# A change to a kernel

A Trainium2 kernel in Tile. Each change is traced through the code before it is run; then its result is given, and at the end why.

## The inputs

The reference program's inputs, by name, type and shape:

~~~text
x: float32 [1250, 512]
src: int32 [40000]
dst: int32 [40000]
L0_gnn_W_self: float32 [512, 512]
L0_gnn_W_neigh: float32 [512, 512]
L0_gnn_b: float32 [512]
L0_ffn_Wr_sp: float32 [512, 8]
L0_ffn_br_sp: float32 [8]
L0_ffn_Wr_fq: float32 [512, 8]
L0_ffn_br_fq: float32 [8]
L0_ffn_Ws1: float32 [512, 256]
L0_ffn_bs1: float32 [256]
L0_ffn_Ws2: float32 [256, 512]
L0_ffn_bs2: float32 [512]
L0_ffn_W1_sp: float32 [8, 512, 256]
L0_ffn_b1_sp: float32 [8, 256]
L0_ffn_W2_sp: float32 [8, 256, 512]
L0_ffn_b2_sp: float32 [8, 512]
L0_ffn_W1_fq: float32 [8, 512, 256]
L0_ffn_b1_fq: float32 [8, 256]
L0_ffn_W2_fq: float32 [8, 256, 512]
L0_ffn_b2_fq: float32 [8, 512]
L1_gnn_Wk: float32 [512, 256]
L1_gnn_bk: float32 [256]
L1_gnn_Wq: float32 [512, 256]
L1_gnn_bq: float32 [256]
L1_gnn_Wv: float32 [512, 256]
L1_gnn_bv: float32 [256]
L1_gnn_Wa: float32 [256, 512]
L1_gnn_ba: float32 [512]
L1_gnn_Wf: float32 [512, 512]
L1_gnn_bf: float32 [512]
L1_ffn_W_gate: float32 [512, 8]
L1_ffn_b_gate: float32 [8]
L1_ffn_W_thr: float32 [512, 1]
L1_ffn_b_thr: float32 [1]
L1_ffn_W_exp: float32 [8, 512, 512]
L1_ffn_b_exp: float32 [8, 512]
~~~

## The kernel

This version passes the check below. Parts that the changes do not touch are left out, as marked.

~~~python
from contextlib import ExitStack
import concourse.bass as bass
import concourse.tile as tile
from concourse import mybir
from concourse.bass import ds
from concourse.masks import make_identity
from concourse._compat import with_exitstack
FP = mybir.dt.float32
FR = mybir.dt.float32r
HP = mybir.dt.float16
I32 = mybir.dt.int32
U16 = mybir.dt.uint16
AF = mybir.ActivationFunctionType
OP = mybir.AluOpType
AX = mybir.AxisListType
PE = mybir.EngineType.PE
ACT = mybir.EngineType.Activation
DVE = mybir.EngineType.DVE
N = 1250
D = 512
E = 8
H = 8
DK = 32
NE = 40000
TP = 125
NT = N // TP
KD = D // 128
S = 2 * NT
OV = 2 * E
NB = OV + 16 + 2 * E
SE = E - 2
XB, XS = NT, 5
EPS = 1e-5
BANK = 512
NU = 5
NP = 1256
# ... lines 37 to 48 stand in the diff
    nc = tc.nc
    PS = bass.MemoryType.PSUM
    const = ctx.enter_context(tc.tile_pool(name="const", bufs=1))
    persist = ctx.enter_context(tc.tile_pool(name="persist", bufs=1))
    dram = ctx.enter_context(tc.tile_pool(name="dram", bufs=1, space=bass.MemoryType.DRAM))
    stage = ctx.enter_context(tc.tile_pool(name="stage", bufs=2))
    small = ctx.enter_context(tc.tile_pool(name="small", bufs=3))
    xnp = ctx.enter_context(tc.tile_pool(name="xnp", bufs=2))
    def tok(i):
        return slice(i * TP, (i + 1) * TP)
    def wide(i):
        return slice(i * TP, i * TP + 128)
    def split(hi, lo, src, engine=nc.vector):
        nc.scalar.copy(hi, src)
        return engine.tensor_tensor(lo, src, hi.bitcast(FP), OP.subtract)
    def fill(s, *parts):
        at, shapes = 0, []
        for m in parts:
            k, c = m.shape[0] // 128, m.shape[1]
            nc.sync.dma_start(s[:, at:at + k * c].rearrange("p (k c) -> p k c", k=k),
                              m.rearrange("(k p) c -> p k c", p=128))
            shapes.append((at, k, c))
            at += k * c
        return s, shapes
    def fetch(stage, *parts):
        return fill(stage.tile([128, KD * D], FP, name="ws", tag="ws"), *parts)
    def halves(fetched, which, dst, by_pool=False):
        s, shapes = fetched
        at, k, c = shapes[which]
        split(*dst, s[:, at:at + k * c].rearrange("p (k c) -> p k c", k=k), nc.gpsimd if by_pool else nc.vector)
        return dst
    def mm3(ps, lhs, rhs, start=True, stop=True):
        n = len(lhs)
        for q, ((lh, ll), (rh, rl)) in enumerate(zip(lhs, rhs)):
# ... lines 83 to 86 left out
    ident = const.tile([128, 128], FP, name="ident")
    make_identity(nc, ident)
    eps = const.tile([TP, 1], FP, name="eps")
    nc.gpsimd.memset(eps, EPS)
    identr = const.tile([128, 128], FR, name="identr")
    nc.vector.tensor_copy(identr, ident)
    x = persist.tile([TP, NT, D], FP, name="x")
    kept = const.tile([TP, NT, 2], FP, name="kept")
    big = [persist.tile([128, KD * D], FR, name=f"big{q}") for q in range(4)]
# ... lines 96 to 106 left out
    zeros = const.tile([128, D // 2], FP, name="zeros")
    nc.vector.memset(zeros, 0.0)
    def clear(q):
        b = OV + 4 * q
        nc.sync.dma_start(Ysd[b * 128:(b + 4) * 128, :].rearrange("(p b) (h c) -> p (b h) c", p=128, h=2),
                          zeros[:, None, :].to_broadcast([128, 8, D // 2]))
    CLEARED = [0, 1, 2, 3, 8, 9, 10]
# ... lines 114 to 122 left out
    nc.gpsimd.iota(e_i, pattern=[[1, E]], base=0, channel_multiplier=0)
# ... lines 124 to 130 left out
    def scales(mv, i=None):
        both = small.tile([TP, 2], FP, name="both") if i is None else kept[:, i, :]
        rstd, shift = both[:, 0:1], both[:, 1:2]
# ... lines 134 to 136 left out
    def stats(i, keep=False):
        return scales(sums(i)[0], i if keep else None)
    def normed(i, scales, by_vector=False, pool=None):
        xn = (pool or xnp).tile([TP, D], FP, name="xn")
        if by_vector:
            nc.vector.tensor_scalar(xn, x[:, i, :], scales[0], scales[1], op0=OP.mult, op1=OP.add)
            return xn
        nc.scalar.activation(xn, x[:, i, :], AF.Identity, bias=scales[1], scale=scales[0])
        return xn
    def transposed(hi, lo, src, psum):
        pt = psum.tile([128, KD, TP], FP, name="pt", tag="sm")
# ... lines 148 to 150 left out
    def rows126(pool, n):
        rows = [pool.tile([TP + 1, D], FR, name=f"xr{q}") for q in range(n)]
        for t in rows:
            nc.gpsimd.memset(t[96:].bitcast(FP), 0.0)
        return rows
    def brought(rows, src):
        r = rows[0]
        rows.append(rows.pop(0))
        nc.sync.dma_start(r[:TP].bitcast(FP), src)
        return r
    def features(r, psum):
        pt = psum.tile([128, KD, TP + 1], FR, name="ptr", tag="sm")
        for k in range(KD):
            nc.tensor.transpose(pt[:, k, :], r[:, k * 128:(k + 1) * 128], identr[:TP + 1, :TP + 1])
        return pt[:, :, :TP].bitcast(FP)
    def spread(i, rows, xt, psum):
        xn = normed(i, stats(i))
        if rows is not None:
            r = brought(rows, xn)
        nc.sync.dma_start(xnd[tok(i), :], xn)
        yield
        if rows is None:
            r = psum.tile([128, KD, TP], FP, name="pt", tag="sm")
            for k in range(KD):
                nc.tensor.transpose(r[:, k, :], xn[:, k * 128:(k + 1) * 128], ident[:TP, :TP])
            (nc.scalar.copy if i < NT - 1 else nc.vector.tensor_copy)(xt, r)
        else:
            nc.vector.tensor_copy(xt, features(r, psum))
        yield
        yield from routed(i, xt, psum)
    def routed(i, xt, psum):
        p = sm(psum, "plg")
# ... lines 183 to 185 left out
        q = slice(2 * i, 2 * i + 2)
        w = [TP, 2, E]
        nc.vector.tensor_tensor(lgt[:, q], p[:TP, :2 * E].rearrange("p (s e) -> p s e", s=2), br, OP.add)
        nc.vector.tensor_reduce(gate[:, q], lgt[:, q], AX.X, OP.max)
        nc.vector.tensor_tensor(dif[:, q], lgt[:, q], gate[:, q, None].to_broadcast(w), OP.subtract)
        nc.vector.tensor_scalar(lgt[:, q], dif[:, q], 0.0, -float(E), op0=OP.is_equal, op1=OP.mult)
        nc.vector.tensor_tensor(lgt[:, q], lgt[:, q], e_i[:, None, :].to_broadcast(w), OP.add)
        nc.vector.tensor_reduce(gate[:, q], lgt[:, q], AX.X, OP.min)
        nc.vector.tensor_tensor(O[:, i].rearrange("p (s e) -> p s e", s=2), lgt[:, q],
                                gate[:, q, None].to_broadcast(w), OP.is_equal)
        yield
    turned_last = []
    def turned(xg, xs, psum):
        pts = [psum.tile([128, KD, 128], FR, name="ptx", tag="sm") for b in range(2)]
        for b, pt in enumerate(pts):
            for k in range(KD):
                nc.tensor.transpose(pt[:, k, :], xg[:, b, k * 128:(k + 1) * 128], identr)
        for b, pt in enumerate(pts):
            r = split(*(t[:, :, b * 128:(b + 1) * 128] for t in xs), pt.bitcast(FP))
        turned_last[:] = [r.ins]
# ... lines 206 to 245 stand in the diff
    nc.sync.dma_start(b_gnn0, a["L0_gnn_b"][None, :].to_broadcast([TP, D]))
    nc.sync.dma_start(xnd[N:, :].rearrange("p (h c) -> p h c", h=2), zeros[:NU * 256 - N, None, :].to_broadcast([NU * 256 - N, 2, D // 2]))
    CTd = dram.tile([NT, TP, N], U16, name="CTd")
# ... lines 249 to 299 stand in the diff
            l = rot.tile([128, KD, 128], FR, name="xl")
            for t in (h, l):
                nc.gpsimd.memset(t[:, :, TP:].bitcast(FP), 0.0)
            transposed(h[:, :, :TP], l[:, :, :TP], xn, pss)
            return [(h[:, k, :], l[:, k, :]) for k in range(KD)]
        ws, ahead = [whole(0), whole(2)], {}
        def matrix(q):
            for k in range(KD):
# ... lines 308 to 315 stand in the diff
                for z, (l, r) in enumerate(((0, 0), (0, 1), (1, 0))):
                    nc.tensor.matmul(p, ahead[i][k][l], w[r][:, k, :], start=k + z == 0, stop=k + z == KD + 1)
                    if k + z < KD + 1:
# ... lines 319 to 346 stand in the diff
            nc.sync.dma_start(xg.bitcast(FP), xnd[u * 256:(u + 1) * 256, :].rearrange("(b p) c -> p b c", p=128))
            return xg
        def unit_ready(u, units):
            if u == 0:
                return turned(units[0], small_pair(3, KD), pss)
            return turned(units[1], [t.rearrange("p b (h c) -> p (b h) c", h=2) for t in units[:2]], pss)
        def router_constants():
            room = fetched[0][0][:TP, 2 * BANK:]
            cols_i = room[:, :128].bitcast(I32)
            nc.gpsimd.iota(cols_i, pattern=[[1, 128]], base=0, channel_multiplier=0)
            cols = room[:, 128:256]
            nc.vector.tensor_copy(cols, cols_i)
            ones, below = (room[:, 256 + 64 * q:256 + 64 * (q + 1)].bitcast(HP)[:, :TP] for q in range(2))
            nc.gpsimd.memset(ones, 1.0)
            nc.gpsimd.affine_select(below, ones, pattern=[[1, TP]], compare_op=OP.is_gt, fill=0.0,
                                    base=0, channel_multiplier=-1)
            tri = room[:, 384:640].rearrange("p (e f) -> p e f", e=2 * E)
            nc.gpsimd.memset(tri, 1.0)
            nc.gpsimd.affine_select(tri, tri, pattern=[[1, 2 * E], [-1, 2 * E]], compare_op=OP.is_ge, fill=0.0,
                                    base=0, channel_multiplier=0)
            node_i = room[:, 640:640 + S].bitcast(I32)
            nc.gpsimd.iota(node_i, pattern=[[TP, NT], [0, 2]], base=0, channel_multiplier=1)
            node = room[:, 680:680 + S // 2].bitcast(HP)
            nc.vector.tensor_copy(node, node_i)
            return cols_i, cols, ones, below, tri, node
        def prefetched():
# ... lines 373 to 380 stand in the diff
            nc.vector.reciprocal(rdeg, rdeg)
            nc.gpsimd.tensor_tensor(x[:, j, :], x[:, j, :], b_gnn0, OP.add)
# ... lines 383 to 427 stand in the diff
                        ct = ctp.tile([TP, N], U16, name="ct")
                        degs = small.tile([TP, 3], FP, name="degs")
                        nc.vector.memset(degs, 0.0)
                        for b, i0 in enumerate(range(0, NT, 4)):
                            ni = min(4, NT - i0)
                            pt = psct.tile([128, 4, 126], FR, name="ptc")
                            for i in range(ni):
                                nc.tensor.transpose(pt[:, i, :], C[:, i0 + i, wide(j)], identr[:126, :126])
                            nc.scalar.activation(
                                ct[:, i0 * TP:(i0 + ni) * TP].rearrange("p (i q) -> p i q", q=TP),
                                pt[:TP, :ni, :TP].bitcast(FP), AF.Copy, accum_out=degs[:, b:b + 1])
                        nc.sync.dma_start(CTd[j], ct)
                        deg = small.tile([TP, 1], FP, name="deg")
                        nc.vector.tensor_reduce(deg, degs, AX.X, OP.add)
                        pa = sm(pss, "pa")
                        for i in range(NT):
                            for q, xw in enumerate((XWh, XWl)):
                                nc.tensor.matmul(pa, C[:TP, i, wide(j)], xw[:, i, :],
                                                 start=(i + q == 0), stop=(i + q == NT))
                            if i in (3, 7) and j > 1:
                                next(parts[j - 2])
                            if i in (1, 5) and j == NT - 1:
                                early_xs.append(unit_ready(len(early_xs), units))
                            if i == NT - 1 and j == NT - 1:
                                next(parts[j - 1])
                        parts.append(finish(j, pa[:TP], deg, rows if j < NT - 2 else None))
                        if j < NT - 1:
                            next(parts[j])
                        if j == NT - 3:
                            units, early_xs = [unit_rows(u) for u in range(3)], []
                        if j == NT - 2:
                            units.append(unit_rows(3))
        with cond.Else():
# ... lines 461 to 489 stand in the diff
                                             start=(c == 0), stop=(c == EC - 1))
                    flat = pc.rearrange("p b c -> p (b c)")[:, :N]
                    ct = cp.tile([TP, N], U16, name="sct")
                    nc.vector.tensor_copy(ct, flat)
                    nc.sync.dma_start(CTd[j], ct)
                    deg = small.tile([TP, 1], FP, name="sdeg")
                    nc.vector.tensor_reduce(deg, ct, AX.X, OP.add)
                    pa = sm(pss, "spa")
                    for i in range(NT):
                        pt = sm(pss, "sptc")
                        both = xnp.tile([TP, D], FP, name="both", tag="xn")
                        cf, ci_ = both[:, :TP], both[:, 128:128 + TP]
                        nc.vector.tensor_copy(cf, ct[:, tok(i)])
                        nc.tensor.transpose(pt[:TP, :TP], cf, ident[:TP, :TP])
                        nc.vector.tensor_copy(ci_, pt[:TP, :TP])
# ... lines 505 to 519 stand in the diff
        n = sum(r.shape[0] for r in rows)
        s = xnp.tile([n, D], FP, name="stk", tag="xn")
        at = 0
        for r in rows:
            nc.sync.dma_start(s[at:at + r.shape[0]], r)
            at += r.shape[0]
        t = pool.tile([96, D], FR, name=name)
        nc.vector.memset(t.bitcast(FP), 0.0)
        for q in (0, 64):
            nc.scalar.copy(t[q:q + n], s)
        nc.vector.tensor_tensor(t[32:32 + n], s, t[:n].bitcast(FP), OP.subtract)
        return t
    def stacked_gates(pool, G, n, psum, name):
        t = pool.tile([96, NP], FR, name=name)
        nc.gpsimd.memset(t.bitcast(FP), 0.0)
        for i0 in range(0, NT, 4):
            ni = min(4, NT - i0)
            pt = psum.tile([128, BANK], FP, name="ptg", tag="sm")
            for i in range(ni):
                nc.tensor.transpose(pt[:n, tok(i)], G[:, i0 + i, :], ident[:TP, :TP])
            src, c = pt[:n, :ni * TP], slice(i0 * TP, (i0 + ni) * TP)
            for q in range(2):
                nc.scalar.copy(t[32 * q:32 * q + n, c], src)
            nc.vector.tensor_tensor(t[64:64 + n, c], src, t[:n, c].bitcast(FP), OP.subtract)
# ... lines 544 to 546 left out
    bp = bctx.enter_context(tc.tile_pool(name="bp", bufs=1))
    pss = psctx.enter_context(tc.tile_pool(name="bps", bufs=8, space=PS))
    with ExitStack() as ph:
        stage2 = ph.enter_context(tc.tile_pool(name="bstage", bufs=2))
        stages = [stage2, stage2, stage, stage]
        ep = ph.enter_context(tc.tile_pool(name="ep", bufs=2))
        b1 = bp.tile([128, 2 * E + 1, 2], FP, name="b1")
        nc.sync.dma_start(b1.rearrange("p e m -> p (e m)"), a["b1_cols"])
        list_i = bp.tile([128, NB], I32, name="list_i")
        regs2 = bp.tile([1, 9], I32, name="regs2")
        hsh, hsl = (bp.tile([128, 2, NU * 256], FR, name=n) for n in ("hsh", "hsl"))
        def rows_of(cols):
            xg = room_for_rows()
            for q in range(2):
                nc.gpsimd.indirect_dma_start(xg[:, q, :].bitcast(FP), None, xnd[:, :],
                                             bass.IndirectOffsetOnAxis(ap=cols[:, q:q + 1], axis=0))
            return xg
        def new_turned(xg):
            return turned(xg, [ep.tile([128, KD, 256], FR, name=f"xs{q}", tag=f"xs{q}") for q in range(2)], pss)
        def pair(pool):
            return [pool.tile([128, 2, D], FR, name=n, tag=n) for n in ("wh1", "wl1")]
        def first_product(xs, w1, bias, h=None, lo=nc.vector, ms=range(2)):
# ... lines 569 to 579 left out
        def second_product(h, w2, dst, in_two=False):
# ... lines 581 to 605 left out
        fp = fr.enter_context(tc.tile_pool(name="fp", bufs=1))
# ... lines 607 to 623 left out
        with tc.high_priority():
# ... lines 625 to 653 left out
            first = fp.tile([TP, 2, S], FP, name="first")
# ... lines 655 to 702 left out
        def of_any(ex, st):
            bias = ep.tile([128, 2], FP, name="bias", tag="bias")
# ... lines 705 to 708 left out
        why = dict(min_val=0, skip_runtime_bounds_check_because="clamped above")
# ... lines 710 to 727 left out
        def first(z):
# ... lines 729 to 733 left out
        with tc.For_i(1, n_ov, 1) as k:
            ex = nc.values_load(regs2[0:1, ds(k + 1, 1)], engines=SPe, max_val=2 * E - 1, **why)
            f, bias = of_any(ex, stage)
# ... lines 737 to 777 left out
    THIRDS = [(0, 500, 4), (500, 500, 4), (1000, 250, 2)]
# ... lines 779 to 785 left out
    def queries(t, pr):
        c0, n, _ = THIRDS[t]
# ... lines 788 to 795 left out
    with ExitStack() as fr:
        f2 = fr.enter_context(tc.tile_pool(name="df2", bufs=3, side="right"))
        fp = fr.enter_context(tc.tile_pool(name="dfp", bufs=1, side="right"))
# ... lines 799 to 806 left out
        ready, parts, last = {}, {}, []
# ... lines 808 to 821 left out
        def normal(i):
            with tc.issue_after(last[0]):
                rstd, shift = scales(parts[i])
# ... lines 825 to 829 left out
        def queries_keys(t, q, m):
            c0, n, _ = THIRDS[t]
            w = COLS[t]
            c = slice(c0, c0 + n)
            dst = (Qd, Kd)[q]
# ... lines 835 to 838 left out
            hi, lo = (f2.tile([128, 500], FR, name=nm)[:, :n] for nm in ("qh", "ql"))
# ... lines 840 to 888 left out
    gc = gctx.enter_context(tc.tile_pool(name="gc", bufs=1, side="right"))
    e1 = octx.enter_context(tc.tile_pool(name="de1", bufs=1, side="right"))
    e2 = octx.enter_context(tc.tile_pool(name="de2", bufs=2, side="right"))
    psc = lctx.enter_context(tc.tile_pool(name="dpsc", bufs=3, space=PS))
    pso = lctx.enter_context(tc.tile_pool(name="dpso", bufs=2, space=PS))
    def counts(t, j):
        c0, n, _ = THIRDS[t]
# ... lines 896 to 898 left out
    steps = [(t, pr, j) for t in range(3) for pr in range(H // 2) for j in range(NT)]
# ... lines 900 to 902 left out
    def part(w, f, k):
        src = f[0][:, k * D:(k + 1) * D]
# ... lines 905 to 911 left out
    def score(s):
        t, pr, j = steps[s]
        c0, n, _ = THIRDS[t]
# ... lines 915 to 968 left out
    def out_a(t, f, bank):
# ... lines 970 to 980 left out
        hi, lo = (o[:, f, :n] for o in o1[t])
# ... lines 982 to 999 left out
    def prepared_gates():
# ... lines 1001 to 1013 left out
        ints = gc.tile([TP, 128], I32, name="gints")
        nc.gpsimd.iota(ints, pattern=[[1, 128]], base=0, channel_multiplier=0)
        g["cols"] = gc.tile([TP, 128], FP, name="gcols")
        nc.vector.tensor_copy(g["cols"], ints)
# ... lines 1018 to 1022 left out
        nc.gpsimd.iota(nint, pattern=[[TP, NT]], base=0, channel_multiplier=1)
        g["node"] = gc.tile([TP, NT], HP, name="gnode")
        nc.vector.tensor_copy(g["node"], nint)
        g["ones"], g["below"] = (gc.tile([TP, TP], HP, name=f"g{n}") for n in ("ones", "below"))
        nc.gpsimd.memset(g["ones"], 1.0)
        nc.gpsimd.affine_select(g["below"], g["ones"], pattern=[[1, TP]], compare_op=OP.is_gt, fill=0.0,
                                base=0, channel_multiplier=-1)
        g["tri"] = gc.tile([1, SE, SE], FP, name="gtri")
        nc.gpsimd.memset(g["tri"], 1.0)
        nc.gpsimd.affine_select(g["tri"], g["tri"], pattern=[[1, SE], [-1, SE]], compare_op=OP.is_ge, fill=0.0,
                                base=0, channel_multiplier=0)
# ... lines 1034 to 1037 left out
    later = []
    for s, (t, pr, j) in enumerate(steps):
# ... lines 1040 to 1058 left out
        if j == NT - 1:
# ... lines 1060 to 1065 left out
            if pr == 3 and t < 2:
                later = [[]] * t + [[(out_a, f) for f in range(KD)]] + [[(out_f, u), (out_f, u + 1)] for u in (0, 2) if t == 0]
# ... lines 1068 to 1073 left out
    with ExitStack() as ph:
        lp = ph.enter_context(tc.tile_pool(name="lp", bufs=1))
        xctx = ExitStack()
        fx = xctx.enter_context(tc.tile_pool(name="fx", bufs=4, side="right"))
        pss = ph.enter_context(tc.tile_pool(name="lps", bufs=8, space=PS))
# ... lines 1079 to 1085 left out
        def weights(f, dst, by_pool=False):
            hi, lo = dst
            for k in range(KD):
                src = f[0][:, k * D:(k + 1) * D]
# ... lines 1090 to 1095 left out
        def turn(i):
            xn = normed(i, (kept[:, i, 0:1], kept[:, i, 1:2]), i % 2, fx)
            nc.sync.dma_start(xn2d[tok(i), :], xn)
            transposed(xTh[:, :, tok(i)], xTl[:, :, tok(i)], xn, pss)
        def logits(t):
# ... lines 1101 to 1107 left out
            def rest():
# ... lines 1109 to 1114 left out
        def gating(i0, i1):
# ... lines 1116 to 1118 left out
            mx, den = (lp.tile([TP, NT], FP, name=nm)[:, :n] for nm in (f"gmx{i0}", f"gden{i0}"))
# ... lines 1120 to 1173 left out
        for add in adds:
# ... lines 1175 to 1177 left out
        qp = ph.enter_context(tc.tile_pool(name="gq", bufs=1))
        q2 = ph.enter_context(tc.tile_pool(name="gq2", bufs=2))
        shape = [TP, NT, SE]
        pr = pss.tile([TP, NT + 1, SE], FP, name="gprk", tag="sm")
        nc.tensor.matmul(pr, gs["below"], O, start=True, stop=False)
        for i in range(NT):
            nc.tensor.matmul(pr[:, i + 1:], gs["ones"], O[:, i:i + 1, :].to_broadcast([TP, NT - i, SE]),
                             start=False, stop=(i == NT - 1))
# ... lines 1186 to 1200 left out
        nc.vector.tensor_tensor(B, B, gs["node"][:, :, None, None].to_broadcast([TP, NT, SE, XB]), OP.mult)
# ... lines 1202 to 1213 left out
        first = qp.tile([TP, SE], FP, name="gfirst")
        nc.vector.tensor_scalar(first, gs["cols"][:, :SE], XB * 128.0, None, op0=OP.mult)
# ... lines 1216 to 1223 left out
        nc.vector.tensor_tensor(tm, gs["tri"], more[:, None, :].to_broadcast([1, SE, SE]), OP.mult)
# ... lines 1225 to 1235 left out
        nc.vector.tensor_tensor(un, gs["cols"][0:1, :MAXB], un, OP.subtract)
        nc.vector.scalar_tensor_tensor(un, ex, float(XB), un, op0=OP.mult, op1=OP.add)
# ... lines 1238 to 1245 left out
        def turned(xg):
            pt = pss.tile([128, KD, 128], FR, name="gptx", tag="sm")
# ... lines 1248 to 1281 left out
        nxt, _ = turned(got.pop(0))
        dense(0, w, 5)()
        why = dict(min_val=0, skip_runtime_bounds_check_because="clamped above")
# ... lines 1285 to 1293 left out
        for at, (e, b) in enumerate(units):
# ... lines 1295 to 1299 left out
            with tc.issue_after(r.ins):
                while len(back) > 4 or back and not waiting:
                    combine(*back.pop(0))
            for _ in range(2):
                if waiting:
                    back.append(fetched_back(*waiting.pop(0)))
            if b == 1:
                w_after = weights(w_next[e + 2], whole((e + 1) % 2 * 2))
                if e + 3 < E:
                    w_next.append(fetch(stage, a["L1_ffn_W_exp"][e + 3]))
# ... lines 1310 to 1314 left out
            if b == XS - 1:
                w_cur = w_after
                for i in range(2 * e, min(NT, 2 * e + 2)):
                    p = sm(pss, "pb")
# ... lines 1319 to 1322 left out
        for i in range(NT):
# ... lines 1324 to 1327 left out
                combine(*fetched_back(*waiting.pop(0)))
            dense(E - 1, w_cur, i)()
            nc.sync.dma_start(out[tok(i), :], x[:, i, :])
    gctx.close()
_OUT = (N, D)
def kernel(**inputs):
    import numpy as _np
    import concourse.bacc as _bacc
    import concourse.tile as _tile
    from concourse import mybir as _mybir
    from concourse.bass_utils import run_bass_kernel_spmd as _run
    v = {n: _np.asarray(x) for n, x in inputs.items()}
    def cols(b):
        return b.reshape(b.shape[0], -1, 128).transpose(2, 0, 1)
    v["W_selfT"] = v.pop("L0_gnn_W_self").T
    v["W_neighT"] = v.pop("L0_gnn_W_neigh").T
    b1 = cols(_np.concatenate([v.pop("L0_ffn_bs1")[None], v.pop("L0_ffn_b1_sp"), v.pop("L0_ffn_b1_fq")]))
    v["b1_rows"] = b1.transpose(1, 0, 2)
    v["b1_cols"] = b1.reshape(128, -1)
    for q in (1, 2):
# ... lines 1348 to 1353 stand in the diff
        x = _np.ascontiguousarray(x)
        arrays[f"in_{name}_dram"] = x
        args[name] = nc.dram_tensor(f"in_{name}_dram", x.shape, _mybir.dt.from_np(x.dtype),
                                    kind="ExternalInput").ap()
    out = nc.dram_tensor("out_0_dram", _OUT, _mybir.dt.float32, kind="ExternalOutput").ap()
    with _tile.TileContext(nc) as tc:
        kernel_body(tc, args, out)
    r = _run(nc, [arrays], core_ids=[0])
    return r.results[0]["out_0_dram"]
~~~

## The check

Each version is built for the chip and then run in the instruction-level simulator with its race detector on. The run must end, and the outputs must be finite and agree with the reference within bounds. A version can fail by a data race, a semaphore race, a deadlock, NaN or inf, wrong values, a read of memory that it has not written, or a refusal by the build. The simulator fills memory that was never written with NaN and refuses most reads of bytes that still belong to an earlier tile. Tile gives a tile its slot at its first write; tiles of one tag take their slots in the order in which the code first writes them, while other ready work may be reordered; a deadlock over slots is found when the kernel is built. The race detector takes semaphore waits and drains, with what follows from them, as order. Queue order serves between TensorE's matmuls and transposes, except in the row-tile case below; on another engine it does not order a compute instruction's write after an earlier compute instruction's read, whatever the distance. It also counts as data races, when nothing orders them, two engines on one PSUM bank and 32-partition quadrant, reads included; two matmuls from different row tiles of one tiling mode into one bank and quadrant; and two Pool instructions in which different Q7 cores both read or both write the same 16 partitions, the cores being counted from each operand's start partition. A wait on an engine's compute instruction covers its earlier compute instructions. Most reads of SBUF or PSUM bytes last written under another tensor's name are refused, padding included.

## Change 1, to the kernel above

~~~diff
--- before.py
+++ after.py
@@ -37,12 +37,35 @@
 GC = 5
 GE = GC * TP
 NG = NE // GE
+SEG = 3
 EC = NE // TP
-CW = 12
-W = 50
-NC = N + W
 SAME = 4096 // GE - 1
-NSTEP = KD + NT * (6 * KD + 1)
+G0 = 3
+NSTEP = NT * (6 * KD + 1)
+def windows():
+    res = []
+    for g in range(NG):
+        chunks, reach = [], 0
+        for c in range(GC):
+            a = SEG if g >= NG // 2 and c >= SEG else 0
+            u = (g * GE + a * TP) / NE
+            k, k1 = (c - a) * TP, (c - a + 1) * TP - 1
+            def rise(edges):
+                return 2 * N * (u + 0.01 * (1 - u)) * edges / NE + N * (edges / NE) ** 2
+            lo = max(0, int(2 * N * u * max(0.0, k - 4 * k ** 0.5) / NE) - 1)
+            w = int(rise(k1 + 4 * k1 ** 0.5)) + 3 - lo
+            at = a and int(rise(a * TP + 5 * (a * TP) ** 0.5)) + 2
+            chunks.append((a, lo, w))
+            reach = max(reach, at + lo + w)
+        res.append((min(max(26, reach + reach % 2), BANK // NT & ~1), chunks))
+    return res
+PLAN = windows()
+for _g in range(0, NG, 4):
+    PLAN[_g:_g + 4] = [(max(w for w, _ in PLAN[_g:_g + 4]), cs) for _, cs in PLAN[_g:_g + 4]]
+CW = max(w for _, cs in PLAN for _, _, w in cs)
+WM = max(w for w, _ in PLAN)
+LATEST = [min(w - max([lo + n for a, lo, n in cs if a] or [0]) for w, cs in PLAN[g & ~3:(g & ~3) + 4]) for g in range(NG)]
+NC = N + WM
 MAGIC = 1.5 * 2.0 ** 23
 @with_exitstack
 def kernel_body(ctx: ExitStack, tc: tile.TileContext, a: dict, out: bass.AP):
@@ -206,40 +229,50 @@
         return xs
     def sm(psum, name):
         return psum.tile([128, BANK], FP, name=name, tag="sm")
-    regs = const.tile([1, NG * GC + 1], I32, name="regs")
+    regs = const.tile([1, 2 * NG + 1], I32, name="regs")
     gctx = ExitStack()
     gp = gctx.enter_context(tc.tile_pool(name="gp", bufs=1))
     rot = gctx.enter_context(tc.tile_pool(name="rot", bufs=2))
     C = gp.tile([126, NT, NC], FR, name="C")
-    cj = gp.tile([TP, TP, GC], HP, name="cj")
+    cj = gp.tile([TP, NT * CW, GC], HP, name="cj")
+    identh = gp.tile([NG, NG], HP, name="identh")
+    nc.scalar.copy(identh, ident[:NG, :NG])
     cells = gp.tile([TP, 2, NG, GC], HP, name="cells")
     b_gnn0 = gp.tile([TP, D], FP, name="b_gnn0")
     xwp = gctx.enter_context(tc.tile_pool(name="xwp", bufs=1))
     XWh = xwp.tile([TP, NT, D], FR, name="XWh")
     XWl = xwp.tile([TP, NT, D], FR, name="XWl")
+    def quarters(m):
+        return [m[k * 128:(k + 1) * 128, :] for k in range(KD)]
     pre_ctx = ExitStack()
     pre = pre_ctx.enter_context(tc.tile_pool(name="pre", bufs=1))
     ids_i = pre.tile([NG, 2, GE], I32, name="ids_i")
+    plan = pre.tile([NG, 2 * GC + 1], FP, name="plan")
     nc.sync.dma_start(ids_i[:, 1, :], a["dst"].rearrange("(g e) -> g e", e=GE))
     nc.scalar.dma_start(ids_i[:, 0, :], a["src"].rearrange("(g e) -> g e", e=GE))
+    nc.sync.dma_start(plan, a["plan"])
     nc.sync.dma_start(x[:, 0, :], a["x"][tok(0), :])
-    fetched = [fetch(stage, a[n]) for n in ("W_neighT", "W_selfT")]
-    for i in range(1, NT):
+    fetched = [fetch(stage, *quarters(a["W_neighT"]))]
+    nc.sync.dma_start(x[:, 1, :], a["x"][tok(1), :])
+    fetched.append(fetch(stage, *quarters(a["W_selfT"])))
+    for i in range(2, NT):
         nc.sync.dma_start(x[:, i, :], a["x"][tok(i), :])
     shift = pre.tile([NG, 1], FP, name="shift")
     nc.gpsimd.memset(shift, -0.496)
     root = pre.tile([TP, 1], FP, name="root")
     nc.scalar.sqrt(root, eps)
-    ci = pre.tile([TP, TP], I32, name="ci")
-    nc.gpsimd.iota(ci, pattern=[[1, TP]], base=0, channel_multiplier=0)
-    nc.vector.memset(C[:, 0, :].bitcast(FP), 0.0)
+    ci = rot.tile([TP, D], I32, name="ci", tag="xh")[:, :NT * CW]
+    nc.gpsimd.iota(ci, pattern=[[1, NT * CW]], base=0, channel_multiplier=0)
     nc.gpsimd.memset(C[:, 5:, :].bitcast(FP), 0.0)
-    with tc.high_priority():
-        hi = pre.tile([NG, GE], FP, name="hi")
-        nc.scalar.activation(hi, ids_i[:, 0, :], AF.Identity, bias=shift, scale=1.0 / TP)
-    for i in range(1, 5):
-        nc.scalar.copy(C[:, i, :], zeros[:126, 0:1].to_broadcast([126, NC]))
-    nc.scalar.copy(cj, ci[:, :, None].to_broadcast([TP, TP, GC]))
+    def cleared(i, engine):
+        engine(C[:, i, :], zeros[:126, 0:1].to_broadcast([126, NC]))
+    cleared(0, nc.vector.tensor_copy)
+    cleared(1, nc.vector.tensor_copy)
+    hi = pre.tile([NG, GE], FP, name="hi")
+    nc.scalar.activation(hi, ids_i[:, 0, :], AF.Identity, bias=shift, scale=1.0 / TP)
+    nc.scalar.copy(cj, ci[:, :, None].to_broadcast([TP, NT * CW, GC]))
+    cleared(2, nc.scalar.copy)
+    cleared(3, nc.scalar.copy)
     for s, n in enumerate(("sp", "fq")):
         nc.sync.dma_start(wr[:, :, s, :], a[f"L0_ffn_Wr_{n}"].rearrange("(k p) e -> p k e", p=128))
         nc.sync.dma_start(br[:, s, :], a[f"L0_ffn_br_{n}"][None, :].to_broadcast([TP, E]))
@@ -249,51 +282,66 @@
     with gctx as ph:
         pss = ph.enter_context(tc.tile_pool(name="pss", bufs=4, space=PS))
         dst4 = ids_i[:, 1, :].rearrange("g (c e) -> g c e", e=TP)
-        lo, dl = (pre.tile([NG, GE], FP, name=n) for n in ("lo", "dl"))
+        dl = pre.tile([NG, GE], FP, name="dl")
         dl4 = dl.rearrange("g (c e) -> g c e", e=TP)
-        fl = pre.tile([NG, GC + 3], FP, name="fl")
-        first, offs, top, bad1 = fl[:, 0:1], fl[:, 1:GC + 1], fl[:, GC + 1:GC + 2], fl[:, GC + 2:]
-        mx = pre.tile([NG, GC], FP, name="mx")
-        ext = pre.tile([NG, 4], FP, name="ext")
+        lo, cell = (pre.tile([NG, GE], HP, name=n) for n in ("lo", "cell"))
+        fl = pre.tile([NG, 4], FP, name="fl")
+        first, at, top, raw = (fl[:, q:q + 1] for q in range(4))
+        seg = pre.tile([NG, 1], FP, name="seg")
+        begin = pre.tile([NG, GC], FP, name="begin")
         nc.vector.tensor_copy(first, dst4[:, 0, 0:1])
-        nc.vector.tensor_tensor(dl4, dst4, dst4[:, :, 0:1].to_broadcast([NG, GC, TP]), OP.subtract)
-        nc.vector.tensor_scalar(offs, dst4[:, :, 0], first, None, op0=OP.subtract)
-        nc.vector.tensor_reduce(mx, dl4, AX.X, OP.max)
-        nc.vector.tensor_reduce(ext[:, 1:2], dl, AX.X, OP.min)
-        nc.vector.tensor_reduce(ext[:, 0:1], mx, AX.X, OP.max)
-        nc.vector.tensor_reduce(ext[:, 2:3], offs, AX.X, OP.max)
-        nc.vector.tensor_reduce(ext[:, 3:4], offs, AX.X, OP.min)
-        nc.vector.tensor_tensor(mx, mx, offs, OP.add)
-        nc.vector.tensor_scalar(ext[:, 0:1], ext[:, 0:1], CW - 0.5, None, op0=OP.is_gt)
-        nc.vector.tensor_scalar(ext[:, 1:2], ext[:, 1:2], -0.5, None, op0=OP.is_lt)
-        nc.vector.tensor_scalar(ext[:, 2:3], ext[:, 2:3], W - CW + 0.5, None, op0=OP.is_gt)
-        nc.vector.tensor_scalar(ext[:, 3:4], ext[:, 3:4], -0.5, None, op0=OP.is_lt)
-        nc.vector.tensor_reduce(top, mx, AX.X, OP.max)
-        nc.vector.tensor_reduce(bad1, ext, AX.X, OP.max)
-        nc.vector.tensor_tensor(top, top, first, OP.add)
-        pf = pss.tile([1, GC + 2, NG], FP, name="pf", tag="sm")
-        for q, c in enumerate([0] + list(range(2, GC + 3))):
-            nc.tensor.transpose(pf[:, q, :], fl[:, c:c + 1], ident[:NG, :NG])
+        nc.vector.tensor_copy(seg, dst4[:, SEG, 0:1])
+        half = slice(NG // 2, NG)
+        nc.vector.tensor_scalar(begin, plan[:, :GC], first, None, op0=OP.add)
+        nc.vector.tensor_scalar(begin[half, SEG:], plan[half, SEG:GC], seg[half], None, op0=OP.add)
+        nc.vector.tensor_tensor(dl4, dst4, begin[:, :, None].to_broadcast([NG, GC, TP]), OP.subtract)
+        nc.vector.tensor_tensor(raw, seg, first, OP.subtract)
+        nc.vector.tensor_scalar(at, raw, 0.0, plan[:, 2 * GC:], op0=OP.max, op1=OP.min)
+        pf = pss.tile([1, 3, NG], FP, name="pf", tag="sm")
+        for q in range(2):
+            nc.tensor.transpose(pf[:, q, :], fl[:, q:q + 1], ident[:NG, :NG])
         nc.vector.tensor_scalar(hi, hi, MAGIC, MAGIC, op0=OP.add, op1=OP.subtract)
         nc.vector.scalar_tensor_tensor(lo, hi, -float(TP), ids_i[:, 0, :], op0=OP.mult, op1=OP.add)
-        nc.vector.scalar_tensor_tensor(dl, hi, float(CW), dl, op0=OP.mult, op1=OP.add)
-        frow = pre.tile([1, GC + 2, NG], FP, name="frow")
-        nc.scalar.copy(frow, pf)
-        nc.vector.tensor_copy(regs[:, :NG], pf[:, 0, :])
-        nc.vector.tensor_copy(regs[:, NG:NG * GC].rearrange("p (g c) -> p c g", c=GC - 1), pf[:, 1:GC, :])
-        for q, t in enumerate((lo, dl)):
-            pj = pss.tile([TP, GC, NG], FP, name="pj", tag="sm")
+        nc.vector.scalar_tensor_tensor(cell, hi, float(CW), dl, op0=OP.mult, op1=OP.add)
+        nc.vector.tensor_copy(regs[:, :2 * NG].rearrange("p (q g) -> p q g", q=2), pf[:, :2, :])
+        for q, t in enumerate((lo, cell)):
+            pj = pss.tile([TP, GC, NG], HP, name="pj", tag="sm")
             for c in range(GC):
-                nc.tensor.transpose(pj[:, c, :], t[:, c * TP:(c + 1) * TP], ident[:NG, :NG])
-            nc.scalar.copy(cells[:, 1 - q].rearrange("p g c -> p c g"), pj)
-        bad = pre.tile([1, 3, NG], FP, name="bad")
-        nc.gpsimd.memset(bad, 0.0)
-        nc.vector.tensor_copy(bad[:, 0, :], frow[:, GC + 1, :])
-        nc.vector.tensor_tensor(bad[:, 1, :NG - 1], frow[:, GC, :NG - 1], frow[:, 0, 1:], OP.is_gt)
-        nc.vector.tensor_tensor(bad[:, 2, :NG - SAME], frow[:, 0, :NG - SAME], frow[:, 0, SAME:], OP.is_ge)
-        flag = pre.tile([1, 1], FP, name="flag")
-        nc.vector.tensor_reduce(flag, bad.rearrange("p a b -> p (a b)"), AX.X, OP.max)
-        nc.vector.tensor_copy(regs[:, NG * GC:], flag)
+                nc.tensor.transpose(pj[:, c, :], t[:, c * TP:(c + 1) * TP], identh)
+            (nc.scalar.copy, nc.vector.tensor_copy)[q](cells[:, 1 - q].rearrange("p g c -> p c g"), pj)
+        def checked():
+            mx, mn = (pre.tile([NG, GC], FP, name=n) for n in ("mx", "mn"))
+            ext = pre.tile([NG, 4], FP, name="ext")
+            out_ = pre.tile([NG, GC], FP, name="out_")
+            nc.vector.tensor_reduce(mx, dl4, AX.X, OP.max)
+            yield
+            nc.vector.tensor_reduce(mn, dl4, AX.X, OP.min)
+            yield
+            nc.vector.tensor_tensor(out_, mx, plan[:, GC:2 * GC], OP.is_gt)
+            nc.vector.tensor_reduce(ext[:, 0:1], out_, AX.X, OP.max)
+            nc.vector.tensor_scalar(mn, mn, -0.5, None, op0=OP.is_lt)
+            nc.vector.tensor_reduce(ext[:, 1:2], mn, AX.X, OP.max)
+            nc.vector.memset(ext[:, 2:], 0.0)
+            nc.vector.tensor_tensor(ext[half, 2:3], raw[half], at[half], OP.not_equal)
+            nc.vector.tensor_tensor(mx, mx, begin, OP.add)
+            nc.vector.tensor_reduce(top, mx, AX.X, OP.max)
+            nc.vector.tensor_reduce(raw, ext, AX.X, OP.max)
+            pt = pss.tile([1, 2, NG], FP, name="pt_", tag="sm")
+            for q in range(2):
+                nc.tensor.transpose(pt[:, q, :], fl[:, 2 + q:3 + q], ident[:NG, :NG])
+            rest = pre.tile([1, 2, NG], FP, name="rest")
+            begun_ = pre.tile([1, NG], FP, name="begun_")
+            nc.vector.tensor_copy(rest, pt)
+            nc.vector.tensor_copy(begun_, regs[:, :NG])
+            bad = pre.tile([1, 3, NG], FP, name="bad")
+            nc.vector.memset(bad, 0.0)
+            nc.vector.tensor_copy(bad[:, 0, :], rest[:, 1, :])
+            nc.vector.tensor_tensor(bad[:, 1, :NG - 1], rest[:, 0, :NG - 1], begun_[:, 1:], OP.is_gt)
+            nc.vector.tensor_tensor(bad[:, 2, :NG - SAME], begun_[:, :NG - SAME], begun_[:, SAME:], OP.is_ge)
+            flag = pre.tile([1, 1], FP, name="flag")
+            nc.vector.tensor_reduce(flag, bad.rearrange("p a b -> p (a b)"), AX.X, OP.max)
+            nc.vector.tensor_copy(regs[:, 2 * NG:], flag)
+            yield
         def prepared(i):
             xn = normed(i, stats(i))
             h = rot.tile([128, KD, 128], FR, name="xh")
@@ -308,8 +356,8 @@
                 part = fetched[q][0][:, k * D:(k + 1) * D]
                 hi, lo = (t[:, k, :] for t in ws[q])
                 nc.scalar.copy(hi, part)
-                nc.gpsimd.tensor_tensor(lo, part, hi.bitcast(FP), OP.subtract)
-                yield
+                r = nc.gpsimd.tensor_tensor(lo, part, hi.bitcast(FP), OP.subtract)
+            return r.ins
         def by_matrix(i, q):
             p, w = sm(pss, f"p{q}"), ws[q]
             for k in range(KD):
@@ -319,28 +367,19 @@
                         yield
             if q == 0:
                 split(XWh[:, i, :], XWl[:, i, :], p[:TP])
+                if i + 1 < NT:
+                    ahead[i + 1] = prepared(i + 1)
             else:
                 nc.scalar.copy(x[:, i, :], p[:TP])
             yield
-        def begun():
-            ahead[0] = prepared(0)
-            yield from matrix(0)
         def steps():
-            yield from by_matrix(0, 0)
-            ahead[1] = prepared(1)
-            yield
-            yield from matrix(1)
-            yield from by_matrix(0, 1)
-            for i in range(1, NT):
-                yield from by_matrix(i, 0)
-                if i + 1 < NT:
-                    ahead[i + 1] = prepared(i + 1)
-                    yield
-                yield from by_matrix(i, 1)
-        for _ in begun():
-            pass
-        pre_ctx.close()
-        rows = rows126(xwp, 2)
+            for i in range(NT):
+                for q, j in ((0, i), (1, i - 1)):
+                    if 0 <= j < NT:
+                        yield from by_matrix(j, q)
+        ahead[0] = prepared(0)
+        matrix(0)
+        with_w = matrix(1)
         xts = [fetched[0][0][:, q * BANK:q * BANK + KD * TP].rearrange("p (k c) -> p k c", k=KD) for q in range(2)]
         def unit_rows(u):
             xg = room_for_rows()
@@ -373,8 +412,8 @@
             f_sh = fetched[1][0], [(0, KD, 256), (KD * 256, 2, D)]
             fill(fetched[1][0], a["L0_ffn_Ws1"], a["L0_ffn_Ws2"])
             return f_sh, halves(f_sh, 0, small_pair(2, KD), by_pool=True)
-        def finish(j, pa, deg, rows=rows):
-            xo = rot.tile([TP, D], FP, name="xo")
+        def finish(j, pa, deg, rows):
+            xo = rot.tile([TP, D], FP, name="xo", tag="xh")
             nc.sync.dma_start(xo, a["x"][tok(j), :])
             rdeg = small.tile([TP, 1], FP, name="rdeg")
             nc.vector.tensor_scalar(rdeg, deg, 1.0, None, op0=OP.max)
@@ -383,45 +422,52 @@
             nc.vector.scalar_tensor_tensor(x[:, j, :], pa, rdeg, x[:, j, :], op0=OP.mult, op1=OP.add)
             nc.vector.scalar_tensor_tensor(x[:, j, :], x[:, j, :], 0.0, xo, op0=OP.max, op1=OP.add)
             return spread(j, rows, xts[j % 2], pss)
-        bad_v = nc.values_load(regs[0:1, NG * GC:], min_val=0, max_val=1,
+        with tc.tile_pool(name="oh", bufs=4) as oh, tc.tile_pool(name="ohj", bufs=3) as ohj, \
+                tc.tile_pool(name="psc", bufs=4, space=PS) as psc:
+            work, checks = steps(), checked()
+            why = dict(min_val=0, skip_runtime_bounds_check_because="all of these are in range")
+            def load_regs(at, engines, most):
+                _, v = nc.values_load_multi_w_load_instructions(regs[0:1, at:at + 4], engines=engines, max_val=most, **why)
+                return list(v)
+            for g in range(NG):
+                w, chunks = PLAN[g]
+                n = max(c[2] for c in chunks)
+                if g % 8 == 7 and g // 8 < 7:
+                    clear(CLEARED[g // 8])
+                if g % 4 == 0:
+                    base = load_regs(g, [PE, ACT], N - 1)
+                    if g >= NG // 2:
+                        later = load_regs(NG + g, [PE], LATEST[g])
+                shape = [TP, NT, n, GC]
+                J = ohj.tile([TP, NT * CW * GC], HP, name="J")[:, :NT * n * GC].rearrange("p (i d c) -> p i d c", d=n, c=GC)
+                nc.vector.tensor_tensor(
+                    J, cj.rearrange("p (i d) c -> p i d c", d=CW)[:, :, :n, :],
+                    cells[:, 0, g, None, None, :].to_broadcast(shape), OP.is_equal)
+                L = oh.tile([TP, TP, GC], HP, name="L")
+                nc.vector.tensor_tensor(
+                    L, cj[:, :TP], cells[:, 1, g, None, :].to_broadcast([TP, TP, GC]), OP.is_equal)
+                win = C[:TP, :, ds(base[g % 4], w)]
+                pc = psc.tile([TP, BANK], FP, name="pc")[:, :NT * w].rearrange("p (i d) -> p i d", d=w)
+                nc.tensor.matmul(pc, identr[:TP, :TP], win, start=True, stop=False)
+                for c, (a_, o, m) in enumerate(chunks):
+                    dst = pc[:, :, o:o + m] if not a_ else pc[:, :, ds(later[g % 4] + o, m)]
+                    nc.tensor.matmul(dst, L[:, :, c], J[:, :, :m, c], start=False, stop=c == GC - 1)
+                nc.scalar.copy(win, pc)
+                if g > 3:
+                    next(checks, None)
+                for _ in range(max(0, (g + 1 - G0) * NSTEP // (NG - G0)) - max(0, (g - G0) * NSTEP // (NG - G0))):
+                    next(work, None)
+            for _ in work:
+                pass
+        f_sh, ws1 = prefetched()
+        with tc.issue_after(with_w):
+            cols_i, cols, ones, below, tri, node = router_constants()
+        pre_ctx.close()
+        rows = rows126(ph.enter_context(tc.tile_pool(name="rp", bufs=1)), 2)
+        bad_v = nc.values_load(regs[0:1, 2 * NG:], min_val=0, max_val=1,
                                skip_runtime_bounds_check_because="an indicator")
         with tc.If(bad_v == 0) as cond:
             with ExitStack() as arm:
-                with tc.tile_pool(name="oh", bufs=4) as oh, \
-                        tc.tile_pool(name="psc", bufs=4, space=PS) as psc:
-                    work = steps()
-                    why = dict(min_val=0, skip_runtime_bounds_check_because="checked before the branch")
-                    def load_regs(at, n, engines, most):
-                        _, v = nc.values_load_multi_w_load_instructions(
-                            regs[0:1, at:at + n], engines=engines, max_val=most, **why)
-                        return list(v)
-                    for g in range(NG):
-                        if g % 8 == 7 and g // 8 < 7:
-                            clear(CLEARED[g // 8])
-                        if g % 4 == 0:
-                            base = load_regs(g, 4, [PE, ACT], N - 1)
-                            offs = load_regs(NG + g * (GC - 1), 4 * (GC - 1), [PE], W - CW)
-                        J = oh.tile([TP, NT, CW, GC], HP, name="J")
-                        shape = [TP, NT, CW, GC]
-                        nc.vector.tensor_tensor(
-                            J, cj[:, :NT * CW].rearrange("p (i d) c -> p i d c", d=CW),
-                            cells[:, 0, g, None, None, :].to_broadcast(shape), OP.is_equal)
-                        L = oh.tile([TP, TP, GC], HP, name="L")
-                        nc.vector.tensor_tensor(
-                            L, cj, cells[:, 1, g, None, :].to_broadcast([TP, TP, GC]), OP.is_equal)
-                        win = C[:TP, :, ds(base[g % 4], W)]
-                        pc = psc.tile([TP, NT, W], FP, name="pc")
-                        nc.tensor.matmul(pc, identr[:TP, :TP], win, start=True, stop=False)
-                        for c in range(GC):
-                            dst = pc[:, :, :CW] if c == 0 else pc[:, :, ds(offs[g % 4 * (GC - 1) + c - 1], CW)]
-                            nc.tensor.matmul(dst, L[:, :, c], J[:, :, :, c], start=False, stop=c == GC - 1)
-                        nc.scalar.copy(win, pc)
-                        for _ in range((g + 1) * NSTEP // NG - g * NSTEP // NG):
-                            next(work, None)
-                    for _ in work:
-                        pass
-                f_sh, ws1 = prefetched()
-                cols_i, cols, ones, below, tri, node = router_constants()
                 with tc.tile_pool(name="ctp", bufs=2) as ctp, tc.tile_pool(name="psct", bufs=4, space=PS) as psct:
                     parts = []
                     for j in range(NT):
@@ -461,29 +507,23 @@
             with ExitStack() as arm:
                 cp = arm.enter_context(tc.tile_pool(name="scp", bufs=1))
                 psc = arm.enter_context(tc.tile_pool(name="spsc", bufs=1, space=PS))
-                for _ in steps():
-                    pass
-                flats = [cp.tile([TP, N + 6], HP, name=f"flat{q}") for q in range(3)]
-                cols = flats[2]
-                ids = fetched[1][0][:TP, :2 * EC].rearrange("p (q c) -> p q c", q=2)
-                ints = fetched[0][0][:TP].bitcast(I32)
-                ids2 = ints[:, :2 * EC].rearrange("p (q c) -> p q c", q=2)
+                flats = [cp.tile([TP, N], HP, name=f"flat{q}") for q in range(3)]
+                col = flats[2]
+                ids = cp.tile([TP, 2, EC], FP, name="ids")
+                ints = cp.tile([TP, 2, EC], I32, name="ints")
                 for q, n in enumerate(("src", "dst")):
-                    nc.sync.dma_start(ids2[:, q, :], a[n].rearrange("(p c) -> p c", p=TP))
-                nc.vector.tensor_copy(ids, ids2)
-                cols_i = ints[:, 2 * EC:2 * EC + N + 6]
-                nc.gpsimd.iota(cols_i, pattern=[[1, N + 6]], base=0, channel_multiplier=0)
-                nc.vector.tensor_copy(cols[:, :N + 6], cols_i)
+                    nc.sync.dma_start(ints[:, q, :], a[n].rearrange("(p c) -> p c", p=TP))
+                nc.vector.tensor_copy(ids, ints)
+                for i in range(NT):
+                    nc.vector.tensor_scalar(col[:, tok(i)], cols[:TP, :TP], float(i * TP), None, op0=OP.add)
                 oh = arm.enter_context(tc.tile_pool(name="soh", bufs=2))
-                for q in CLEARED:
-                    clear(q)
                 for j in range(NT):
                     pc = psc.tile([TP, 3, BANK], FP, name="spc")
                     for c in range(EC):
                         od = oh.tile([TP, TP], HP, name="od")
-                        nc.vector.tensor_scalar(od, cols[:, tok(j)], ids[:, 1, c:c + 1], None, op0=OP.is_equal)
+                        nc.vector.tensor_scalar(od, col[:, tok(j)], ids[:, 1, c:c + 1], None, op0=OP.is_equal)
                         os_ = flats[c % 2][:, :N]
-                        nc.vector.tensor_scalar(os_, cols[:, :N], ids[:, 0, c:c + 1], None, op0=OP.is_equal)
+                        nc.vector.tensor_scalar(os_, col, ids[:, 0, c:c + 1], None, op0=OP.is_equal)
                         for b in range(3):
                             w = min(BANK, N - b * BANK)
                             nc.tensor.matmul(pc[:, b, :w], od, os_[:, b * BANK:b * BANK + w],
@@ -505,15 +545,13 @@
                         for q, xw in enumerate((XWh, XWl)):
                             nc.tensor.matmul(pa[:TP], ci_, xw[:, i, :].bitcast(FP),
                                              start=(i + q == 0), stop=(i + q == NT))
-                    parts = finish(j, pa[:TP], deg)
+                    parts = finish(j, pa[:TP], deg, rows)
                     if j < NT - 1:
                         next(parts)
                         next(parts)
                     if j < NT - 2:
                         next(parts)
                 nxg[0] = 0
-                f_sh, ws1 = prefetched()
-                cols_i, cols, ones, below, tri, node = router_constants()
                 units = [unit_rows(u) for u in range(4)]
                 early_xs = [unit_ready(u, units) for u in range(2)]
     def stacked_rows(pool, rows, name):
@@ -1348,6 +1386,8 @@
         v[f"W{q}_all"] = _np.concatenate([v.pop(f"L0_ffn_W{q}_{s}") for s in ("sp", "fq")])
     for n in ("bq", "bk", "ba"):
         v[f"{n}_cols"] = cols(v.pop(f"L1_gnn_{n}")[None])[:, 0]
+    v["plan"] = _np.array([[c[1] for c in cs] + [c[2] - 0.5 for c in cs] + [LATEST[g]]
+                           for g, (_, cs) in enumerate(PLAN)], _np.float32)
     nc = _bacc.Bacc("TRN2", target_bir_lowering=False, num_devices=1)
     arrays, args = {}, {}
     for name, x in v.items():
~~~

### Trace

1. The hunks in order.
 - Constants: `W` goes; `windows()`, `PLAN`, `CW`, `WM`, `LATEST` and `NC = N + WM` come; `NSTEP` changes.
 - Setup: `regs` becomes `[1, 2 * NG + 1]`, `cj` becomes `[TP, NT * CW, GC]`, and `identh` and `plan` are new. `ci` moves to `rot` under tag `"xh"`. The zeroing of `C` is rewritten around `cleared(i, engine)`. The fetches are split by `quarters`.
 - Preparation: `dl`, `lo`, `cell`, `begin`, `at` and `raw` are rebuilt, the transposes into `pj` become HP, and the range tests move into the generator `checked()`.
 - Projection: `matrix` is no longer a generator and `steps()` is reordered.
 - Main loop: it moves in front of the `tc.If`, with a window `w` per group. `prefetched`, `router_constants` and `rows126` move too.
 - Else arm: `flats`, `ids` and `ints` get their own tiles.
 - Host: input `plan`.

2. Window sizes. NG = 40000/625 = 64 and `BANK // NT & ~1` = 51 & ~1 = 50, so w ≤ 50 and `pc` uses at most 500 of the 512 fp32 columns of one bank. At g = 63, u ≈ 0.984. Chunk 0 has lo = 0 and w = int(10.4) + 3 = 13. Chunk 2 has lo = 10 and w = 27 + 3 - 10 = 20. The later chunks have a = 3; chunk 4 there has lo = 3 and w = 19. CW is then about 20 and NT * CW about 200, above the 125 that `cj[:, :TP]` needs and below D = 512, the width of the `ci` tile. The sizes hold together.

3. Small operands. `half` starts at partition 32, and `raw[half]`, `at[half]` and `plan[half, ...]` all start there, so no Vector instruction mixes start quadrants. The `pj` transposes take HP data with HP `identh` into an HP tile; 64 elements per column block are an even run, and each block starts at a multiple of 128 bytes. The Trainium skill states that a 2-byte transpose writes pairs, and that an even, word-aligned run lands where addressed. `identh` is written by `nc.scalar.copy(identh, ident[:NG, :NG])` before use. `cell` stays near 9 * 20 plus a small offset for rows inside the plan, which fp16 holds exactly. These operands are legal on the shapes shown.

4. Zeroing of `C`, planes i = 0..9 of `[126, NT, NC]`. Does every plane have a writer? The old code had `nc.vector.memset(C[:, 0, :]...)`, `for i in range(1, 5)` on ScalarE, and `nc.gpsimd.memset(C[:, 5:, :]...)`. That covered 0, 1-4 and 5-9.
 The new code has `cleared(0, nc.vector.tensor_copy)`, `cleared(1, nc.vector.tensor_copy)`, `cleared(2, nc.scalar.copy)`, `cleared(3, nc.scalar.copy)` and the unchanged GpSimd memset of 5 to 9. Plane 4 is in none of them.

5. Could plane 4 be written elsewhere before the first read? `C` is created in this hunk, so the left-out lines that precede it cannot write it. The header `+229,50` agrees with the 50 printed lines, so no fifth call is hidden here. The three lines after the hunk touch `b_gnn0`, `xnd` and `CTd`. The next hunk begins with `dst4` and ends with `psct`; in it, `C` is touched only by `win = C[:TP, :, ds(base[g % 4], w)]`. `checked()`, `prepared`, `matrix`, `by_matrix` and `steps` write `XWh`, `XWl`, `x`, `ws` and the small tiles, not `C`. Nothing writes plane 4.

6. First reader. At g = 0, `nc.tensor.matmul(pc, identr[:TP, :TP], win, start=True, stop=False)` takes all ten planes of `win`, plane 4 included, w columns from `base[0]`. `nc.scalar.copy(win, pc)` writes plane 4 only afterwards, and from this product. The read needs no particular schedule or input: it is an unwritten part of `C` at the first trip. If the simulator only let the NaN fill through, columns 4w to 5w of `pc` would be NaN and the copy would put them back in `C`. At g = 1 and on to g = 63, every window column not yet visited meets the same bytes. The direct description is a read of memory that was never written.

7. Would an earlier event fail first? PSUM: `pss` 4 and `psc` 4 make 8 banks, and `psc` closes before `psct` opens 4; the Else arm's `spsc` takes 3 beside `pss`. `ci` and `xh` share tag slots of 2048 bytes per partition (512 int32; 4 * 128 fp32), and `ci` is written by the iota first. The SBUF sum cannot be formed from the printed lines.

8. Scheduling counts. `by_matrix` yields 11 times inside and once at the end, 12 in all. Twenty calls give 240 yields against NSTEP = 4 * 6 * 10 + 10 = 250, and `for _ in work` drains any rest. `checks` yields three times from g = 4 on, so `regs[:, 2 * NG:]` is written before `bad_v` is loaded after the loop. `with_w` is the last subtraction of `matrix(1)`, issued before it is used in `tc.issue_after`. `ahead[1]` is set at the end of the first `by_matrix(0, 0)`, before `by_matrix(1, 0)` uses it. These places hold.

9. Moved reads. `router_constants` now writes `fetched[0][0]` after the loop, past column 1024, while `xts` uses 0-1011; the `matrix(0)` reads are long issued and Tile orders the tile's bytes. The Else arm reads `cols`, `ids` and `ints` that are written before it. No second fault appears here.

10. Weighing. One certain fault stands: plane 4 of `C` has no initial write, and the identity matmul of the first group reads it on every schedule. NaN in the results would be its consequence, and the wait and slot logic shows no earlier stop. The forecast is a failure by a read of never-written memory.

Verdict before the run: it reads memory that it has not written, or goes out of bounds (chance of passing: 4 in 100).

### Result

The version read memory that it had not written, or went out of bounds.

~~~text
RuntimeError: Attempt to read data for sbuf tensor C_108 (id: 25) accessed memory that's partially uninitialized
~~~

## Trying a fix

Steps 4 to 6 found it: `C_108` in the message is the tile `C`, and "partially uninitialized" fits plane 4, the only one of ten planes that `cleared(0..3)` and the GpSimd memset of `5:` leave unwritten. The repair must supply that plane's zeros before `win` is read.

~~~diff
--- before.py
+++ after.py
@@ -274,4 +274,5 @@
     cleared(2, nc.scalar.copy)
     cleared(3, nc.scalar.copy)
+    cleared(4, nc.scalar.copy)
     for s, n in enumerate(("sp", "fq")):
         nc.sync.dma_start(wr[:, :, s, :], a[f"L0_ffn_Wr_{n}"].rearrange("(k p) e -> p k e", p=128))
~~~

One more ScalarE copy zeroes plane 4 over 126 partitions and all `NC` columns, as the old loop did, so every window and every later transpose of `C` reads written bytes. It needs no new tile or slot, and Tile orders it before the first matmul. The remaining risk is a second fault behind this early stop, in the moved loop, the slot sharing under `xh` or the new plan; the trace found none. Chance of passing: 88 in 100.

The patched version gave wrong values.

~~~text
output 0 (1250, 512): relative error 1.918e-01 (under 2e-2 is asked for); farthest at (1135, 417): -1.1393829584121704 for 7.140525817871094
~~~

### A second try, on top of the first

The uninitialized read is gone: the first patch cured its fault, and one that it hid now shows. Row 1135 lies in token tile 9, rows 1125 to 1249. In the rewritten `steps()`, `for i in range(NT)` pairs `(0, i)` with `(1, i - 1)`. The second index runs from -1 to 8, so `by_matrix(9, 1)` is never called: 19 calls with 228 yields, not the 20 and 240 of step 8. `x[:, 9, :]` keeps the raw input where `finish(9, ...)` expects the product with `W_selfT`, and adds bias, neighbours and residual to it. The old loop called both matrices for every tile. A repair must supply that one call. An eleventh trip does so; the printed guard `0 <= j < NT` already skips `j` = 10 and `j` = -1.

~~~diff
--- before.py
+++ after.py
@@ -375,5 +375,5 @@
             yield
         def steps():
-            for i in range(NT):
+            for i in range(NT + 1):
                 for q, j in ((0, i), (1, i - 1)):
                     if 0 <= j < NT:
~~~

The added trip skips `(0, 10)` and runs `by_matrix(9, 1)`, which reads `ahead[9]` and writes `x[:, 9, :]`. The yields become 240, within `NSTEP` = 250, and `for _ in work` takes any rest before `prefetched()` reuses the fetched weights. `ahead[10]` is never asked for, and the live tiles match earlier trips. The risk is another wrong value elsewhere; the window and register arithmetic recounts cleanly. Chance of passing: 90 in 100.

The patched version passed the check.

The pass confirms the two patches together: with the first patch the read was no longer refused, and the changed loop bound brings the output within bounds. It does not separate which windows or tiles are right, and the patched version was not run on a chip. The patches cure both faults, add no order beyond the data's own and give up nothing of the change. For plane 4, lowering the GpSimd memset's start from 5 to 4 would also serve.

## Why change 1 failed

The rule that refuses the read comes from the check as stated: memory must be written before it is read. The first kernel also read a window across all ten planes (`win = C[:TP, :, ds(base[g % 4], W)]`), there protected by a complete zeroing.

The second rule is that a generator which pairs trip i with tile i - 1 must still serve its last tile, for example by one trip more than there are tiles or by a call after the loop. This follows from the code's own indices, and here, where `x[:, 9, :]` already held the raw input, no part of the check guards it except the comparison with the reference. In the first kernel `steps()` needed no such trip, because it ran both calls for tile 0 before its loop, and `by_matrix(i, 0)` and `by_matrix(i, 1)` within the same trip for every later tile. Draining `work` after the loop finishes only what the generator contains, so it could not supply a call that was never in it.

On a chip, not run, the code makes plane 4 accumulate edge counts onto whatever SBUF held, so the adjacency would depend on leftover bytes. That is harm, not only a checker objection.

The trace in hindsight. The forecast named the failure that came first. Step 4 decided it, by listing the planes that the new calls write and finding 4 in none; step 6 led it to the first group's matmul. A slip stands in step 5: "The next hunk begins with `dst4` and ends with `psct`". The `dst4` hunk ends inside `prepared`, and `win` and `psct` stand in a later hunk. The lines between are printed and write no part of `C`, so the finding holds.

A graver slip stands in step 8: "Twenty calls give 240 yields". The printed `steps()` makes 19 calls with 228 yields, so "These places hold" is false, and step 10's "One certain fault stands" misses the second. The run with plane 4 mended showed it as wrong values, and the patched version, with the extra trip, passed. Counting the pairs (q, j) that the two nested loops let through would have found it before any run.

Two smaller slips change nothing in the verdict. Step 1 says that `flats` gets its own tiles, but it had them already and only its width changes. Step 9 says that the Else arm's `cols`, `ids` and `ints` are written before it: only `cols` is, while `ids` and `ints` are written inside the arm, ahead of their reads.

Recounted and correct: widths 13, 20 and 19, 11 + 1 yields per call, `NSTEP` = 250, 50 printed lines. Step 7 rightly left the SBUF sum open; the run reaching a read shows that the build accepted the space.

To carry over. When a change splits the zeroing of one buffer into calls per plane, list the indices that old and new calls cover, and compare the union with what the first read spans. Do the same for a reordered loop: list the calls it makes, last index included, before trusting a count of them.
